# Expert gate/up weight split: shared between GpSimd and the Vector engine, and moved earlier in the shared-expert loop

A Trainium2 kernel in raw Bass, reviewed for correctness before it was run.

## The reference

~~~python
import numpy as np
import jax
import jax.numpy as jnp
def _softmax(x, axis=-1):
    return jax.nn.softmax(x, axis=axis)
def _gelu(x):
    return jax.nn.gelu(x, approximate=True)
def _silu(x):
    return jax.nn.silu(x)
def _sigmoid(x):
    return jax.nn.sigmoid(x)
def _layernorm(x, axis=-1, eps=1e-05):
    m = jnp.mean(x, axis=axis, keepdims=True)
    v = jnp.var(x, axis=axis, keepdims=True)
    return (x - m) / jnp.sqrt(v + eps)
def _scatter_add(tgt, idx, src, axis=0):
    return tgt.at[idx].add(src)
def _segment_sum(src, seg, n):
    return jax.ops.segment_sum(src, seg, n)
kernel_name = 'mk_vit_tower_cls_d1_tok_img768_r4_64a31e'
def setup_inputs(seed: int=0):
    np.random.seed(seed)
    _w = jnp.asarray
    def _rec_inputs():
        import jax
        import jax.numpy as jnp
        _rk = jax.random.key(seed)
        x = 1.64766e-05 + 1.00005 * jax.random.normal(jax.random.fold_in(_rk, 1), (4, 3, 512, 192), jnp.float32)
        cls_tok = 0.02 * jax.random.normal(jax.random.fold_in(_rk, 5), (1, 1, 192), jnp.float32)
        return (x, cls_tok)
    x, cls_tok = _rec_inputs()
    def _L0_tok_setup():
        import jax, jax.numpy as jnp
        import numpy as np
        NUM_BANDS = 6
        D_MODEL = 192
        B, N = (2, 512)
        IN_FEATURES = 3 * NUM_BANDS * 2 * D_MODEL
        key = jax.random.key(seed)
        k_xyz, k_w = jax.random.split(key)
        xyz = jax.random.normal(k_xyz, (B, 3, N, D_MODEL), dtype=jnp.float32)
        freq_bands = 2.0 ** jnp.linspace(0.0, NUM_BANDS - 1, NUM_BANDS).astype(jnp.float32)
        bound = 1.0 / np.sqrt(IN_FEATURES)
        W = jax.random.uniform(k_w, (D_MODEL, IN_FEATURES), dtype=jnp.float32, minval=-bound, maxval=bound)
        return {'xyz': xyz, 'freq_bands': freq_bands, 'W': W}
    _L0_tok_all = _L0_tok_setup()
    _L0_tok_in = {k: v for k, v in _L0_tok_all.items() if k in ('freq_bands', 'W')}
    del _L0_tok_all
    def _L0_attn_setup():
        import jax, jax.numpy as jnp
        import numpy as np
        B, L, D, M = (1, 512, 192, 64)
        key = jax.random.key(seed)
        ks = jax.random.split(key, 9)
        def w(k, shape):
            return jax.random.normal(k, shape, jnp.float32) * shape[0] ** (-0.5)
        x = jax.random.normal(ks[0], (B, L, D), jnp.float32)
        Wq = w(ks[1], (D, M))
        Wk = w(ks[2], (D, M))
        Wv = w(ks[3], (D, D))
        Wf = w(ks[4], (D, M))
        bf = jnp.zeros((M,), jnp.float32)
        Wo = w(ks[5], (D, D))
        gamma = jnp.ones((D,), jnp.float32)
        beta = jnp.zeros((D,), jnp.float32)
        return {'x': x, 'Wq': Wq, 'Wk': Wk, 'Wv': Wv, 'Wf': Wf, 'bf': bf, 'Wo': Wo, 'gamma': gamma, 'beta': beta}
    _L0_attn_all = _L0_attn_setup()
    _L0_attn_in = {k: v for k, v in _L0_attn_all.items() if k in ('Wq', 'Wk', 'Wv', 'Wf', 'bf', 'Wo', 'gamma', 'beta')}
    del _L0_attn_all
    def _L0_ffn_setup():
        import jax, jax.numpy as jnp
        import numpy as np
        B, S, D = (4, 256, 192)
        E = 8
        H = 192
        HS = 768
        TOPK_ROUTED = 2
        key = jax.random.key(seed)
        ks = jax.random.split(key, 10)
        w = lambda k, shape: jax.random.normal(k, shape, dtype=jnp.float32) * 0.02
        return {'x': jax.random.normal(ks[0], (B, S, D), dtype=jnp.float32), 'router_w': w(ks[1], (D, E)), 'w_gate': w(ks[2], (E, D, H)), 'w_up': w(ks[3], (E, D, H)), 'w_down': w(ks[4], (E, H, D)), 'ws_gate': w(ks[5], (D, HS)), 'ws_up': w(ks[6], (D, HS)), 'ws_down': w(ks[7], (HS, D)), 'sg_w': w(ks[8], (D, 1)), 'sg_b': jnp.zeros((1,), jnp.float32)}
    _L0_ffn_all = _L0_ffn_setup()
    _L0_ffn_in = {k: v for k, v in _L0_ffn_all.items() if k in ('router_w', 'w_gate', 'w_up', 'w_down', 'ws_gate', 'ws_up', 'ws_down', 'sg_w', 'sg_b')}
    del _L0_ffn_all
    return {'x': x, 'cls_tok': cls_tok, 'L0_tok_freq_bands': _L0_tok_in['freq_bands'], 'L0_tok_W': _L0_tok_in['W'], 'L0_attn_Wq': _L0_attn_in['Wq'], 'L0_attn_Wk': _L0_attn_in['Wk'], 'L0_attn_Wv': _L0_attn_in['Wv'], 'L0_attn_Wf': _L0_attn_in['Wf'], 'L0_attn_bf': _L0_attn_in['bf'], 'L0_attn_Wo': _L0_attn_in['Wo'], 'L0_attn_gamma': _L0_attn_in['gamma'], 'L0_attn_beta': _L0_attn_in['beta'], 'L0_ffn_router_w': _L0_ffn_in['router_w'], 'L0_ffn_w_gate': _L0_ffn_in['w_gate'], 'L0_ffn_w_up': _L0_ffn_in['w_up'], 'L0_ffn_w_down': _L0_ffn_in['w_down'], 'L0_ffn_ws_gate': _L0_ffn_in['ws_gate'], 'L0_ffn_ws_up': _L0_ffn_in['ws_up'], 'L0_ffn_ws_down': _L0_ffn_in['ws_down'], 'L0_ffn_sg_w': _L0_ffn_in['sg_w'], 'L0_ffn_sg_b': _L0_ffn_in['sg_b']}
def reference(x, cls_tok, L0_tok_freq_bands, L0_tok_W, L0_attn_Wq, L0_attn_Wk, L0_attn_Wv, L0_attn_Wf, L0_attn_bf, L0_attn_Wo, L0_attn_gamma, L0_attn_beta, L0_ffn_router_w, L0_ffn_w_gate, L0_ffn_w_up, L0_ffn_w_down, L0_ffn_ws_gate, L0_ffn_ws_up, L0_ffn_ws_down, L0_ffn_sg_w, L0_ffn_sg_b):
    import jax
    import jax.numpy as jnp
    def _L0_tok_ref(xyz, freq_bands, W):
        import jax, jax.numpy as jnp
        import numpy as np
        NUM_BANDS = 6
        D_MODEL = 192
        B, N = (2, 512)
        IN_FEATURES = 3 * NUM_BANDS * 2 * D_MODEL
        b, c, n, d = xyz.shape
        xb = 2.0 * jnp.pi * xyz[..., None] * freq_bands
        feat = jnp.concatenate([jnp.sin(xb), jnp.cos(xb)], axis=-1)
        feat = feat.reshape(b, n, -1)
        return jnp.einsum('bnf,of->bno', feat, W)
    def _L0_attn_ref(x, Wq, Wk, Wv, Wf, bf, Wo, gamma, beta):
        import jax, jax.numpy as jnp
        import numpy as np
        B, L, D, M = (1, 512, 192, 64)
        m_dim = Wq.shape[1]
        scale = m_dim ** (-0.5)
        q = (jax.nn.elu(x @ Wq) + 1.0) * scale
        k = jax.nn.elu(x @ Wk) + 1.0
        v = x @ Wv
        forget = jax.nn.sigmoid(x @ Wf + bf)
        log_f = jnp.log(jnp.clip(forget, 1e-06, None))
        log_f_cum = jnp.clip(jnp.cumsum(log_f, axis=1), -20.0, 20.0)
        exp_neg = jnp.exp(-log_f_cum)
        exp_pos = jnp.exp(log_f_cum)
        kv = k[..., :, None] * v[..., None, :]
        cum_kv = jnp.cumsum(exp_neg[..., None] * kv, axis=1)
        Mstate = exp_pos[..., None] * cum_kv
        z = exp_pos * jnp.cumsum(exp_neg * k, axis=1)
        numerator = jnp.einsum('blm,blmd->bld', q, Mstate)
        denominator = jnp.einsum('blm,blm->bl', q, z)[..., None] + 1e-06
        h = numerator / denominator
        mu = jnp.mean(h, axis=-1, keepdims=True)
        var = jnp.var(h, axis=-1, keepdims=True)
        normed = (h - mu) / jnp.sqrt(var + 1e-05) * gamma + beta
        return normed @ Wo
    def _L0_ffn_ref(x, router_w, w_gate, w_up, w_down, ws_gate, ws_up, ws_down, sg_w, sg_b):
        import jax, jax.numpy as jnp
        import numpy as np
        B, S, D = (4, 256, 192)
        E = 8
        H = 192
        HS = 768
        TOPK_ROUTED = 2
        probs = jax.nn.softmax(x @ router_w, axis=-1)
        gates, idx = jax.lax.top_k(probs, TOPK_ROUTED)
        gates = gates / jnp.sum(gates, axis=-1, keepdims=True)
        n_exp = router_w.shape[1]
        dense_g = jnp.sum(jax.nn.one_hot(idx, n_exp, dtype=x.dtype) * gates[..., None], axis=-2)
        g = jax.nn.silu(jnp.einsum('bsd,edh->bseh', x, w_gate))
        u = jnp.einsum('bsd,edh->bseh', x, w_up)
        expert_out = jnp.einsum('bseh,ehd->bsed', g * u, w_down)
        routed = jnp.einsum('bse,bsed->bsd', dense_g, expert_out)
        shared = jax.nn.silu(x @ ws_gate) * (x @ ws_up) @ ws_down
        alpha = jax.nn.sigmoid(x @ sg_w + sg_b)
        return alpha * shared + (1.0 - alpha) * routed
    h = _L0_tok_ref(x, L0_tok_freq_bands, L0_tok_W)
    h = jnp.concatenate([jnp.broadcast_to(cls_tok, (h.shape[0], 1, h.shape[2])), h], axis=1)
    h = h + _L0_attn_ref(_layernorm(h, axis=-1), L0_attn_Wq, L0_attn_Wk, L0_attn_Wv, L0_attn_Wf, L0_attn_bf, L0_attn_Wo, L0_attn_gamma, L0_attn_beta)
    h = h + _L0_ffn_ref(_layernorm(h, axis=-1), L0_ffn_router_w, L0_ffn_w_gate, L0_ffn_w_up, L0_ffn_w_down, L0_ffn_ws_gate, L0_ffn_ws_up, L0_ffn_ws_down, L0_ffn_sg_w, L0_ffn_sg_b)
    return h
_drawn_inputs = setup_inputs
def setup_inputs(seed=0):
    import zlib
    import numpy as np
    out = dict(_drawn_inputs(seed))
    spreads = {'L0_attn_bf': (0.0, 0.546), 'L0_attn_gamma': (1.0, 0.2), 'L0_attn_beta': (0.0, 0.1)}
    factors = {'L0_attn_Wf': 3.137,
     'L0_ffn_router_w': 8.0,
     'L0_ffn_w_gate': 8.0,
     'L0_ffn_w_up': 8.0,
     'L0_ffn_w_down': 8.0,
     'L0_ffn_ws_gate': 5.451,
     'L0_ffn_ws_up': 5.468,
     'L0_ffn_ws_down': 5.351,
     'L0_ffn_sg_w': 8.0}
    for name, (base, spread) in spreads.items():
        noise = np.random.default_rng([zlib.crc32(name.encode()), seed]).standard_normal(out[name].shape)
        drawn = base * np.exp(spread * noise) if base else spread * noise
        out[name] = jnp.asarray(drawn.astype(out[name].dtype))
    for name, factor in factors.items():
        out[name] = (out[name] * factor).astype(out[name].dtype)
    return out
~~~

## The kernel before

This version passed the check below.

Parts that the change does not touch are left out, as marked.

~~~python
from contextlib import ExitStack
import numpy as np
import concourse.bass as bass
from concourse import mybir
F32 = mybir.dt.float32
F32R = mybir.dt.float32r
BF16 = mybir.dt.bfloat16
I32 = mybir.dt.int32
ALU = mybir.AluOpType
ACT = mybir.ActivationFunctionType
AX_X = mybir.AxisListType.X
P = 128
B = 4
C3 = 3
T = 512
D = 192
DB = D - P
NF = 6
M = 64
NE = 8
HS = 768
NCS = HS // P
NT = T // P
J = C3 * D
JC = J // P
NG = 2 * JC + 1
SLOTS = 3
CLS = 2
NR = NE + 2
NTOK = B * T + CLS
NBLK = B * NT + 1
NQ = B * NCS
NQB = 20
NTILE = (2 * NTOK - NE) // P + NE
XD = D + DB
ROW = XD + 2
C_DEST, C_GATE = XD, XD + 1
GROUPS = (1, 2, 4, 5, 5, 5, 7, 5, 5)
NXS = 22
NYR = 4
EP = 4
SP_ = 2
LNS = 14
TOPS = 12
GSTEPS = 3
PSTEPS = 20
RSQRT_SEED = float(0x5F3759DF)
TWO_PI = float(np.float32(2.0 * np.pi))
HALF_PI = float(np.float32(0.5 * np.pi))
LN_EPS = 1e-5
DEN_EPS = 1e-6
MAX_ODDS = float(np.float32(1e6) - np.float32(1.0))
CLIP = 20.0
FAR = 1e30
TOK = ((0, 1), (2, 3))
DN0, RT, A0, A1, A2 = 3, 4, 5, 6, 7
XT, GU, HT, YB = (5, 6), (0, 1), 7, 2
CLS_UP = (5, 6, 7)
AV_BANK, WO_BANK = (A2, A1), (A1, A0)
Q_X1, Q_QKV, Q_V23, Q_RK3, Q_SCORES, Q_AV, Q_X2, Q_WO, Q_X3, Q_LG, Q_RK = 1, 2, 3, 4, 5, 6, 8, 9, 11, 12, 14
Q_SPLIT = (7, 10, 13, 15)
PACK = {}
for name_, cols_ in (("ident", P), ("causal", P), ("qk_a", 2 * M), ("qk_b", 2 * M), ("ff_a", 2 * M), ("ff_b", 2 * M),
                     ("v_a", D), ("v_b", D), ("neg_bf", 1), ("gb_a", 2), ("gb_b", 2), ("wr", 2 * NR), ("sgb", 1),
                     ("rank", NE), ("o_a", D), ("o_b", D), ("dest", 2 * NBLK), ("iota", NTILE)):
    PACK[name_] = (sum(n for _, n in PACK.values()), cols_)
PACKED = sum(n for _, n in PACK.values())
def build(nc, xT, wT, freqs, cls_tok, packed, wsa, wsb, wds, wea, web, wdea, wdeb, blank, slots, ydram, out):
    with ExitStack() as ctx:
        def sb(name, shape, dt=F32):
            return ctx.enter_context(nc.sbuf_tensor(name, shape, dt))
        def sem(name):
            return ctx.enter_context(nc.semaphore(name))
        with ExitStack() as first:
            w_tok = first.enter_context(nc.sbuf_tensor("w_tok", [P, NG, 2 * 3, D], F32))
            feat = first.enter_context(nc.sbuf_tensor("feat", [P, SLOTS, 6, T], F32))
            x = first.enter_context(nc.sbuf_tensor("x", [P, JC + 1, T], F32))
        e_hi, e_lo, e_b = (sb(n, [P, NE, 2 * D], F32R) for n in ("e_hi", "e_lo", "e_b"))
        sr = sb("sr", [P, 2, D])
        yr = sb("yr", [P, NYR, D])
        with ExitStack() as second:
            raw_a = second.enter_context(nc.sbuf_tensor("raw_a", [P, NE, 2 * D], F32))
            raw_b = second.enter_context(nc.sbuf_tensor("raw_b", [P, NE, 2 * D], F32))
        with ExitStack() as third:
            xs = third.enter_context(nc.sbuf_tensor("xs", [P, NXS, ROW], F32))
            wd_ea = third.enter_context(nc.sbuf_tensor("wd_ea", [P, NE, D], F32))
            wd_eb = third.enter_context(nc.sbuf_tensor("wd_eb", [P, NE, D], F32))
        yin = sb("yin", [P, 2, B, NT, D])
        pad = sb("pad", [P, SLOTS * 6 * T - 2 * B * NT * D])
        s_ring = sb("s_ring", [P, 2, T])
        hid_ring = sb("hid_ring", [P, 3, T])
        pack = sb("pack", [P, PACKED])
        def part(name, lo=0, hi=P):
            c0, n = PACK[name]
            return pack[lo:hi, c0:c0 + n]
        wqk_a, wff_a, wv_a, wo_a, gb_a = (part(n) for n in ("qk_a", "ff_a", "v_a", "o_a", "gb_a"))
        wqk_b, wff_b, wv_b, wo_b = (part(n, DB, P) for n in ("qk_b", "ff_b", "v_b", "o_b"))
        gb_b, neg_bf, sgb = part("gb_b", 0, DB), part("neg_bf"), part("sgb")
        ident, causal = part("ident"), part("causal")
        rank = part("rank")
        iota = part("iota", 0, 1)
        dest = part("dest").bitcast(I32).rearrange("p (c n) -> p c n", c=2)
        wr_raw = part("wr").rearrange("p (h n) -> p h n", h=2)
# ... lines 104 to 113 left out
        H = sb("H", [P, B, NT, D])
# ... lines 115 to 119 left out
        with nc.sbuf_tensor("r", [P, 7, T], F32) as r:
# ... lines 121 to 128 left out
        with ExitStack() as fourth:
            raw_sa = fourth.enter_context(nc.sbuf_tensor("raw_sa", [P, NCS * 2 * P], F32))
            raw_sb = fourth.enter_context(nc.sbuf_tensor("raw_sb", [P, NCS * 2 * P], F32))
# ... lines 132 to 161 left out
        ps = ctx.enter_context(nc.psum_tensor("ps", [P, 8, 512], F32))
        R_E, R_PHI, R_S, R_P, R_C, R_QK, R_K = range(7)
        at = r[:, 0:4, :]
        xt_b = r[DB:P, R_K, :]
        names = """w_small f_in ws_in wds_in wde_in cls_in blank_in split_hi split_done router_split consts_ok
# ... lines 167 to 173 left out
            g_psum u_psum silu_ready hid_ready down_ready out_ready
            eraw_in esplit_hi esplit_done rxt_psum rxh_ready rxl_ready rgu_psum rsilu_ready rhid_ready
            rht_psum rhtr_ready rdn_psum ry_ready hidt_zero
            gc_psum siluc_ready hidc_ready htc_psum htc_ready downc_ready sharedc_ready
            yc_in done_step final_ready finalc_ready out_dma clsout_dma"""
        S = {n: sem(n) for n in names.split()}
        (w_small, f_in, ws_in, wds_in, wde_in, cls_in, blank_in, split_hi, split_done, router_split, consts_ok,
# ... lines 181 to 187 left out
         g_psum, u_psum, silu_ready, hid_ready, down_ready, out_ready,
         eraw_in, esplit_hi, esplit_done, rxt_psum, rxh_ready, rxl_ready, rgu_psum, rsilu_ready, rhid_ready,
         rht_psum, rhtr_ready, rdn_psum, ry_ready, hidt_zero,
         gc_psum, siluc_ready, hidc_ready, htc_psum, htc_ready, downc_ready, sharedc_ready,
# ... lines 192 to 211 left out
        def choice(a):
            TP = width(a)[1]
            lo, hi = (NT, NT + 1) if a == 0 else (0, NT)
            return oh1[0:TP, lo:hi, :], oh2[0:TP, lo:hi, :]
        def alphas(a):
            TP = width(a)[1]
# ... lines 218 to 243 left out
        def _(sp):
# ... lines 245 to 247 left out
                    sp.dma_start(x[:, k, :], xT[b, k * P:(k + 1) * P, :]).then_inc(sem_, 16)
                else:
                    for half in range(2):
                        sp.dma_start(x[half * DB:(half + 1) * DB, k, :], xT[b, JC * P:J, :]).then_inc(sem_, 16)
            def load_wt(k):
                if k < 2 * JC:
                    j0 = (k // 2) * P
                    src = wT[j0:j0 + P, :, :].rearrange("j (c q i) o -> j c q (i o)", c=2, q=2)[:, :, k % 2, :]
                    sp.dma_start(w_tok[:, k, :, :].rearrange("p (c i) o -> p c (i o)", c=2), src).then_inc(wt_in[k], 16)
                else:
                    for half in range(2):
                        src = wT[JC * P:J, :, :].rearrange("j (c f) o -> j c f o", f=2)[:, :, half, :]
                        sp.dma_start(w_tok[half * DB:(half + 1) * DB, k, :, :], src).then_inc(wt_in[k], 16)
            for half in range(2):
                sp.dma_start(f_col[half * DB:(half + 1) * DB, :],
                             freqs[half:half + 1, :].to_broadcast([DB, NF + 3])).then_inc(f_in, 16)
            load_x(0, 0)
            load_wt(0)
            sp.dma_start(h_c[:, 0, :], cls_tok[0:1, :].to_broadcast([CLS, D])).then_inc(cls_in, 16)
            load_wt(1)
            sp.dma_start(pack[:, :], packed).then_inc(w_small, 16)
            for k in range(2, NG):
                if k % 2 == 0:
                    load_x(0, x_block(k))
                load_wt(k)
            sp.dma_start(raw_sa[:, :], wsa).then_inc(ws_in, 16)
            sp.dma_start(raw_sb[:, :], wsb).then_inc(ws_in, 16)
            def next_x(a):
                for k in range(JC + 1):
                    sp.wait_ge(r_ready, NG * a + min(2 * k + 2, NG))
                    load_x(a + 1, k)
            next_x(0)
            sp.dma_start(slots, blank).then_inc(blank_in, 16)
            sp.dma_start(w_down[:, :, :].rearrange("p c d -> p (c d)"), wds).then_inc(wds_in, 16)
            next_x(1)
            next_x(2)
            sp.wait_ge(tok_group, NG * B)
            for p in range(EP):
                cut = slice(p * NE // EP, (p + 1) * NE // EP)
                cols = slice(cut.start * 2 * D, cut.stop * 2 * D)
                sp.dma_start(raw_a[:, cut, :].rearrange("p e n -> p (e n)"), wea[:, cols]).then_inc(eraw_in, 16)
                sp.dma_start(raw_b[:, cut, :].rearrange("p e n -> p (e n)"), web[:, cols]).then_inc(eraw_in, 16)
            sp.wait_ge(esplit_done, EP)
            sp.dma_start(wd_ea[:, :, :].rearrange("p e d -> p (e d)"), wdea).then_inc(wde_in, 16)
            sp.dma_start(wd_eb[:, :, :].rearrange("p e d -> p (e d)"), wdeb).then_inc(wde_in, 16)
            sp.wait_ge(scat, scattered(B))
            s = 0
            for g, n in enumerate(GROUPS):
                if s >= NXS:
                    last = s + n - 1 - NXS
                    for i in range(NYR):
                        sp.wait_ge(yscat[i], 16 * (last // NYR + 1))
                sp.dma_start(xs[:, s % NXS:s % NXS + n, :],
                             slots[s * P:(s + n) * P, :].rearrange("(s p) c -> p s c", p=P)).then_inc(xs_in[g], 16)
                s += n
            for i in range(NYR):
                sp.wait_ge(yscat[i], 16 * len(range(i, NTILE, NYR)))
            for b in range(B):
                for c in range(2):
                    lo = c * NTOK + b * T
                    sp.dma_start(yin[:, c, b, :, :],
                                 ydram[lo:lo + T, :].rearrange("(i p) d -> p i d", p=P)).then_inc(y_in[b], 16)
            for c in range(2):
                lo = c * NTOK + B * T
                sp.dma_start(y_cls[:, c, :], ydram[lo:lo + CLS, :]).then_inc(yc_in, 16)
            def store(b):
                sp.wait_ge(final_ready, b + 1)
                sp.dma_start(out[b, 1:T + 1, :].rearrange("(i p) d -> p i d", p=P), H[:, b, :, :]).then_inc(out_dma, 16)
            for b in range(B - 1):
                store(b)
            sp.wait_ge(finalc_ready, 1)
            for b in range(B):
                sp.dma_start(out[b, 0:1, :], h_c[0:1, 0, :]).then_inc(clsout_dma, 16)
            store(B - 1)
            sp.wait_ge(out_dma, 16 * B)
            sp.wait_ge(clsout_dma, 16 * B)
        @block.gpsimd
        def _(pool):
            def rounds(a, k):
                q = NG * a + k
                if not (q < SLOTS):
                    pool.wait_ge(tok_group, q - SLOTS + 1)
                if a == 0 and k == 0:
                    pool.wait_ge(f_in, 32)
                pool.wait_ge(xc_in[x_block(k)], x_parts(k) * (a + 1))
                for i in range(3):
                    fi = f_index(k, i)
                    ins = pool.tensor_scalar(feat[:, k % SLOTS, i, :].bitcast(I32), x[:, x_block(k), :],
                                             f_col[:, fi:fi + 1], 1.0, ALU.mult, ALU.mult)
                ins.then_inc(n_ready, 1)
            def second_payload(a):
                pool.wait_ge(xn2_ready, a + 1)
                if a >= 2:
                    pool.wait_ge(scat, scattered(a - 1))
                for a_ in ((0, 1) if a == 1 else (a,)):
                    TP, nt = width(a_)[1:]
                    b0 = NBLK - 1 if a_ == 0 else (a_ - 1) * NT
                    one_, two_ = payload(a_), payload(a_, 1)
                    pool.tensor_copy(two_[:, :, 0:XD], one_[:, :, 0:XD])
                    for c, p_ in enumerate((one_, two_)):
                        ins = pool.tensor_copy(p_[:, :, C_DEST].bitcast(I32), dest[0:TP, c, b0:b0 + nt])
                ins.then_inc(payb_ready, 1)
            def scatter(a, t):
                if t == 0:
                    pool.wait_ge(blank_in, 16)
                    pool.wait_ge(payb_ready, a)
                    pool.wait_ge(gates_ready, a + 1)
                    pool.wait_ge(slots_ready, a)
                TP = CLS if t == NT else P
                for c in range(2):
                    idx = posi[0:TP, a % 2, t, c:c + 1]
                    pool.indirect_dma_start(slots, bass.IndirectOffsetOnAxis(ap=idx, axis=0),
                                            (pay_a[a % 2], pay_b)[c][0:TP, t, :], None).then_inc(scat, 16)
            def y_scatter(s):
                pool.wait_ge(ry_ready, s + 1)
                idx = xs[:, s % NXS, C_DEST:C_DEST + 1].bitcast(I32)
                pool.indirect_dma_start(ydram, bass.IndirectOffsetOnAxis(ap=idx, axis=0),
                                        yr[:, s % NYR, :], None).then_inc(yscat[s % NYR], 16)
            for b in range(B):
                for k in range(NG):
                    rounds(b, k)
                    if b >= 2:
                        if k == 1:
                            second_payload(b - 1)
                        for t in {6: (0,), 7: (1, 2), 8: (3, 4)}.get(k, ()):
                            if t < ranked(b - 1):
                                scatter(b - 1, t)
            second_payload(B - 1)
            for t in range(ranked(B - 1)):
                scatter(B - 1, t)
            second_payload(B)
            for t in range(ranked(B)):
                scatter(B, t)
            for s in range(NTILE):
                y_scatter(s)
        @block.scalar
        def _(act):
            def sines(a, k, halves=(0, 1)):
                q = NG * a + k
                if 0 in halves:
                    act.wait_ge(r_ready, q + 1)
                    act.activation(feat[:, k % SLOTS, 0:3, :], feat[:, k % SLOTS, 0:3, :], ACT.Sin,
                                   scale=TWO_PI).then_inc(sin_ready, 1)
                if 1 in halves:
                    act.activation(feat[:, k % SLOTS, 3:6, :], feat[:, k % SLOTS, 3:6, :], ACT.Sin,
                                   bias=half_pi[:, :], scale=-TWO_PI).then_inc(sin_ready, 1)
            def take_h(b):
                act.wait_ge(tok_group, NG * (b + 1))
                if b == 0:
                    act.wait_ge(split_done, SP_)
                for i in range(2):
                    ins = act.activation(H[:, b, 2 * i:2 * i + 2, :].rearrange("p a b -> p (a b)"),
                                         ps[:, TOK[b % 2][i], 0:2 * D], ACT.Copy)
                ins.then_inc(h_ready, 1)
            def attn1(a):
                W, TP, nt = width(a)
                act.wait_ge(xpose1, a + 1)
                act.activation(xt_a[:, 0:W], ps[:, A0, 0:W], ACT.Copy).then_inc(xta_ready, 1)
            def take_v(a, i):
                W, TP, nt = width(a)
                if i == 0:
                    act.wait_ge(v01_psum, a + 1)
                else:
                    act.wait_ge(v23_psum, a)
                n = min(2, nt)
                ins = act.activation(v[0:TP, 2 * i:2 * i + n, 0:D],
                                     ps[0:TP, (A1, A0)[i], 0:n * D].rearrange("p (t d) -> p t d", d=D), ACT.Copy)
                if nt == 1 or i == 1:
                    ins.then_inc(v_ready, 1)
            def odds(a):
                W, TP, nt = width(a)
                act.wait_ge(f_psum, a + 1)
                act.activation(r[:, R_S, 0:W], ps[:, A0, 0:W], ACT.Exp, bias=neg_bf[:, :],
# ... lines 421 to 477 left out
            def split_hi_piece(p):
                act.wait_ge(ws_in, 32)
                n = NCS * 2 * P // SP_
                cut, cols = slice(p * NCS // SP_, (p + 1) * NCS // SP_), slice(p * n, (p + 1) * n)
                act.activation(wa_hi[:, cut, :, :].rearrange("p c t n -> p (c t n)"), raw_sa[:, cols], ACT.Copy)
                act.activation(wb[:, cut, :, :].rearrange("p c t n -> p (c t n)"), raw_sb[:, cols],
                               ACT.Copy).then_inc(split_hi, 1)
            def expert_hi(p):
                act.wait_ge(eraw_in, 32 * EP)
                cut = slice(p * NE // EP, (p + 1) * NE // EP)
                act.activation(e_hi[:, cut, :].rearrange("p e n -> p (e n)"),
                               raw_a[:, cut, :].rearrange("p e n -> p (e n)"), ACT.Copy)
                act.activation(e_b[:, cut, :].rearrange("p e n -> p (e n)"),
                               raw_b[:, cut, :].rearrange("p e n -> p (e n)"), ACT.Copy).then_inc(esplit_hi, 1)
            def tile_high(s):
                act.wait_ge(rxt_psum, s + 1)
# ... lines 494 to 558 left out
            for q in range(NQB):
# ... lines 560 to 580 left out
                if q == Q_RK:
                    take_ranks(B)
                if q in Q_SPLIT:
                    expert_hi(Q_SPLIT.index(q))
            for i in range(NTILE + 2):
                if i < NTILE:
# ... lines 587 to 597 left out
        def _(dve):
            def layernorm(src, dst, a, which, TP, nt, done, twice=False, parts=(0, 1, 2)):
# ... lines 600 to 621 left out
                if 2 in parts:
                    for i in range(nt):
                        ins = dve.tensor_scalar(dst[0:TP, i, 0:D], src[0:TP, i, 0:D], mv[0:TP, i, 0:1],
                                                y[0:TP, i:i + 1], ALU.subtract, ALU.mult)
                        if twice:
                            ins = dve.tensor_scalar(dst[0:TP, i, D:XD], src[0:TP, i, P:D], mv[0:TP, i, 0:1],
                                                    y[0:TP, i:i + 1], ALU.subtract, ALU.mult)
                    ins.then_inc(done, 1)
            def remainders(a, k):
# ... lines 631 to 633 left out
                for i in range(3):
                    fi = f_index(k, i)
                    ins = dve.scalar_tensor_tensor(feat[:, s, i, :], x[:, x_block(k), :], f_col[:, fi:fi + 1],
                                                   feat[:, s, i, :].bitcast(I32), ALU.mult, ALU.subtract)
                ins.then_inc(r_raw, 1)
                dve.wait_ge(r_raw, q + 1)
# ... lines 640 to 741 left out
            def attn8(a):
                W, TP, nt = width(a)
                xh_a_, xl_a_, xh_b_, xl_b_ = operands(a)
                dve.wait_ge(xh_ready, a + 1)
                dve.tensor_tensor(xl_a_, ps[:, A2, 0:W], xh_a_.bitcast(F32), ALU.subtract)
                dve.tensor_tensor(xl_b_, ps[:, A1, 0:W], xh_b_.bitcast(F32), ALU.subtract).then_inc(xl_ready, 1)
            def router(a):
                W, TP, nt = width(a)
# ... lines 750 to 770 left out
                assert step[0] == TOPS
                dve.tensor_tensor(dz[0:TP, 0:nt, 0], top[0:TP, 2, 0:nt], top[0:TP, 0, 0:nt], ALU.subtract)
                dve.tensor_scalar(dz[0:TP, 0:nt, 1], lg[0:TP, 0:nt, NE], sgb[0:TP, 0:1], -1.0, ALU.add,
                                  ALU.mult).then_inc(dz_ready, 1)
# ... lines 775 to 797 left out
            def places(a, parts=(0, 1, 2)):
# ... lines 799 to 807 left out
                if 0 in parts:
# ... lines 809 to 812 left out
                    next_(dve.tensor_copy(nba[:, :], nbi[:, :]))
                    next_(dve.tensor_tensor(new[:, :], nba[:, :], nbk[:, :], ALU.subtract))
                    next_(dve.tensor_tensor_scan(incl[:, :], one[:, 0:1].to_broadcast([P, NE]), new[:, :],
                                                 nxt[:, 0:1], ALU.mult, ALU.add))
                    next_(dve.tensor_tensor(excl[:, :], incl[:, :], new[:, :], ALU.subtract))
                    dve.scalar_tensor_tensor(th[:, :], nbk[:, :], float(P), cnt[:, :], ALU.mult, ALU.subtract)
                    dve.scalar_tensor_tensor(base[:, :], cnt[:, :], -1.0, dold[:, :], ALU.add, ALU.add)
                    next_(dve.tensor_tensor(gap[:, :], excl[:, :], nbk[:, :], ALU.subtract))
                    next_(dve.scalar_tensor_tensor(dd[:, :], gap[:, :], float(P), dold[:, :], ALU.mult, ALU.subtract))
                if 1 in parts:
                    dve.tensor_tensor(slot_, rk, wide(base[:, :]), ALU.add)
# ... lines 824 to 832 left out
                    ins = dve.tensor_copy(posi[:, a % 2, 0:n, :], posf[:, 0:n, :])
                    ins.then_inc(slots_ready, 1)
                    next_(dve.tensor_copy(cnt[:, :], aft[:, :]))
                if 2 in parts:
                    wide_t = iota.unsqueeze(2).to_broadcast([1, NTILE, NE - 1])
                    firsts = excl[0:1, 1:NE].unsqueeze(1).to_broadcast([1, NTILE, NE - 1])
                    dve.tensor_copy(nbk[:, :], nba[:, :])
                    dve.tensor_copy(nxt[:, :], incl[:, NE - 1:NE])
                    dve.tensor_scalar(em_w[:, :], iota, incl[0:1, NE - 1:NE], -float(NE - 1), ALU.is_ge, ALU.mult)
                    dve.tensor_tensor(em_z[:, :, :], wide_t, firsts, ALU.is_ge)
                    next_(dve.scalar_tensor_tensor(grow[:, :], new[:, :], 0.0, dd[:, :], ALU.is_gt, ALU.mult))
                    next_(dve.tensor_tensor(dold[:, :], dold[:, :], grow[:, :], ALU.add))
                    next_(dve.tensor_reduce(em_r[:, :], em_z[:, :, :], AX_X, ALU.add))
                    next_(dve.tensor_tensor(emap[:, :], emap[:, :], em_w[:, :], ALU.add))
                    next_(dve.tensor_tensor(emap[:, :], emap[:, :], em_r[:, :], ALU.add))
                    if a == B:
                        dve.tensor_copy(emapi[:, :], emap[:, :]).then_inc(emap_ready, 1)
            def hidden(q):
                dve.wait_ge(u_psum, q + 1)
                dve.wait_ge(silu_ready, q + 1)
                if q >= 3:
                    dve.wait_ge(down_ready, q - 2)
                dve.tensor_tensor(hid_ring[:, q % 3, :], s_ring[:, q % 2, :], ps[:, shared_bank(q, 1), :],
                                  ALU.mult).then_inc(hid_ready, 1)
            def finish(f):
                dve.wait_ge(down_ready, NCS * (f + 1))
                for t in range(NT):
                    h_ = H[:, f, t, :]
                    ins = dve.scalar_tensor_tensor(h_, ps[:, DN0 + t // 2, (t % 2) * D:(t % 2 + 1) * D],
                                                   alpha[:, f * NT + t:f * NT + t + 1], h_, ALU.mult, ALU.add)
                ins.then_inc(out_ready, 1)
            def split_piece(p):
                n = NCS * 2 * P // SP_
                cut, cols = slice(p * NCS // SP_, (p + 1) * NCS // SP_), slice(p * n, (p + 1) * n)
                dve.wait_ge(split_hi, p + 1)
                dve.tensor_tensor(wa_lo[:, cut, :, :].rearrange("p c t n -> p (c t n)"), raw_sa[:, cols],
                                  wa_hi[:, cut, :, :].rearrange("p c t n -> p (c t n)").bitcast(F32), ALU.subtract)
                low = wb[DB:P, cut, :, :].rearrange("p c t n -> p (c t n)")
                dve.tensor_tensor(low, raw_sb[DB:P, cols], low.bitcast(F32), ALU.subtract).then_inc(split_done, 1)
            def expert_lo(p):
                cut = slice(p * NE // EP, (p + 1) * NE // EP)
                dve.wait_ge(esplit_hi, p + 1)
                dve.tensor_tensor(e_lo[:, cut, :].rearrange("p e n -> p (e n)"),
                                  raw_a[:, cut, :].rearrange("p e n -> p (e n)"),
                                  e_hi[:, cut, :].rearrange("p e n -> p (e n)").bitcast(F32), ALU.subtract)
                low = e_b[DB:P, cut, :].rearrange("p e n -> p (e n)")
                dve.tensor_tensor(low, raw_b[DB:P, cut, :].rearrange("p e n -> p (e n)"), low.bitcast(F32),
                                  ALU.subtract).then_inc(esplit_done, 1)
            def tile_low(s):
                dve.wait_ge(rxh_ready, s + 1)
                if s >= 2:
                    dve.wait_ge(rgu_psum, s - 1)
                dve.tensor_tensor(xlr[:, s % 2, :], ps[:, XT[s % 2], 0:2 * P], xhr[:, s % 2, :].bitcast(F32),
                                  ALU.subtract).then_inc(rxl_ready, 1)
            def tile_hidden(s):
                dve.wait_ge(rsilu_ready, s + 1)
                if s >= 2:
                    dve.wait_ge(rht_psum, s - 1)
                dve.tensor_tensor(hidt[:, s % 2, 0:D], sr[:, s % 2, :], ps[:, GU[s % 2], D:2 * D],
                                  ALU.mult).then_inc(rhid_ready, 1)
            def tile_out(s):
                dve.wait_ge(rdn_psum, s + 1)
                if s >= NYR:
                    dve.wait_ge(yscat[s % NYR], 16 * (s // NYR))
                dve.tensor_scalar(yr[:, s % NYR, :], ps[:, YB, 0:D], xs[:, s % NXS, C_GATE:C_GATE + 1], None,
                                  ALU.mult).then_inc(ry_ready, 1)
            def cls_hidden(n):
                dve.wait_ge(siluc_ready, n + 1)
                u = ps[0:CLS, CLS_UP[n], :].rearrange("p (j h m) -> p j h m", j=2, h=2)
                dve.tensor_tensor(hid_cls[:, n, :, :], s_cls[:, n, :, :], u[:, :, 1, :], ALU.mult).then_inc(hidc_ready, 1)
            def cls_hidden_t():
                dve.wait_ge(htc_psum, 1)
                dve.tensor_copy(ht_cls[:, :], ps[:, CLS_UP[0], 0:NCS * CLS]).then_inc(htc_ready, 1)
            def cls_shared():
                dve.wait_ge(downc_ready, 1)
                dve.scalar_tensor_tensor(h_c[:, 0, :], ps[0:CLS, CLS_UP[1], 0:D], alphas(0)[:, 0:1], h_c[:, 0, :],
                                         ALU.mult, ALU.add).then_inc(sharedc_ready, 1)
                dve.wait_ge(sharedc_ready, 1)
            def flat(t):
                return t.rearrange("p i d -> p (i d)")
            def combine(b):
                dve.wait_ge(y_in[b], 32)
                if b < B - 1:
                    dve.wait_ge(out_ready, b + 1)
                h_ = flat(H[:, b, :, :])
                dve.tensor_tensor(h_, h_, flat(yin[:, 0, b, :, :]), ALU.add).then_inc(done_step, 1)
                dve.wait_ge(done_step, b + 1)
# ... lines 920 to 953 left out
            dve.wait_ge(router_split, 1)
            dve.tensor_tensor(wra_lo[:, :], wr_raw[:, 0, :], wra_hi[:, :].bitcast(F32), ALU.subtract)
            dve.tensor_tensor(wrb[DB:P, :], wr_raw[DB:P, 1, :], wrb[DB:P, :].bitcast(F32),
                              ALU.subtract).then_inc(router_split, 1)
            remainders(0, 3)
            attn2(0)
# ... lines 960 to 1010 left out
            for q in range(NQB):
# ... lines 1012 to 1041 left out
                if q >= 1 and q % NCS == 0:
                    finish(q // NCS - 1)
                if q in Q_SPLIT:
                    expert_lo(Q_SPLIT.index(q))
            dve.memset(hidt[:, :, D:2 * P], 0.0).then_inc(hidt_zero, 1)
            for i in range(NTILE + 3):
# ... lines 1048 to 1073 left out
        def _(pe):
# ... lines 1075 to 1185 left out
            def router(a):
# ... lines 1187 to 1192 left out
                for i in range(nt):
                    o, c = ps[0:TP, logit_bank(a), 16 * i:16 * i + NR], slice(i * P, i * P + TP)
                    pe.matmul(o, xh_a_[:, c], wra_hi[:, :], start=True, stop=False)
                    pe.matmul(o, xh_a_[:, c], wra_lo[:, :], start=False, stop=False)
# ... lines 1197 to 1228 left out
                if i == 1 and q >= 1:
                    pe.wait_ge(silu_ready, q)
                if q in (1, 2) and bank in TOK[1]:
                    pe.wait_ge(h_ready, B)
                if NQB <= q < NQB + 2:
                    if bank == YB:
                        pe.wait_ge(ry_ready, NTILE)
                    else:
                        pe.wait_ge(rhid_ready, NTILE - (NTILE - 1 - bank) % 2)
                xh_a_, xl_a_, xh_b_, xl_b_ = operands(f + 1)
                product(ps[:, bank, :], c, i, xh_a_, xl_a_, xh_b_, xl_b_).then_inc((g_psum, u_psum)[i], 1)
            def up(q):
                up_one(q, 0)
                up_one(q, 1)
            def down(q):
                f, c = q // NCS, q % NCS
                pe.wait_ge(hid_ready, q + 1)
                if q == 0:
                    pe.wait_ge(h_ready, B)
                    pe.wait_ge(dz_ready, B)
                    pe.wait_ge(wds_in, 16)
                if c == 0 and f >= 1:
                    pe.wait_ge(out_ready, f)
                for t in range(NT):
                    ins = pe.matmul(ps[:, DN0 + t // 2, (t % 2) * D:(t % 2 + 1) * D],
                                    hid_ring[:, q % 3, t * P:(t + 1) * P], w_down[:, c, :],
                                    start=(c == 0 and t % 2 == 0), stop=(c == NCS - 1), skip_group_check=True)
                ins.then_inc(down_ready, 1)
            def tile_x(s):
                if s == sum(GROUPS[0:group_of(s)]):
                    pe.wait_ge(xs_in[group_of(s)], 16)
                if s >= 2:
                    pe.wait_ge(rxl_ready, s - 1)
                pe.transpose(ps[:, XT[s % 2], 0:P], xs[:, s % NXS, 0:P], ident)
                pe.transpose(ps[:, XT[s % 2], P:2 * P], xs[:, s % NXS, P:XD], ident).then_inc(rxt_psum, 1)
            def tile_up(s, e):
                o = ps[:, GU[s % 2], 0:2 * D]
                def of(w):
                    return w[:, bass.ds(e, 1), :].rearrange("p e n -> p (e n)")
                pe.wait_ge(rxh_ready, s + 1)
                pe.wait_ge(rxl_ready, s + 1)
                if s == 0:
                    pe.wait_ge(esplit_done, EP)
                if s >= 2:
                    pe.wait_ge(rhid_ready, s - 1)
                xh, xl = xhr[:, s % 2, :], xlr[:, s % 2, :]
                pe.matmul(o, xh[:, 0:P], of(e_hi), start=True, stop=False)
                pe.matmul(o, xh[:, 0:P], of(e_lo), start=False, stop=False)
                pe.matmul(o, xl[:, 0:P], of(e_hi), start=False, stop=False)
                pe.matmul(o, xh[:, P:2 * P], of(e_b), start=False, stop=False)
                pe.matmul(o, xl[:, P:2 * P], of(e_b), start=False, stop=True).then_inc(rgu_psum, 1)
            def tile_hidden_t(s):
                pe.wait_ge(rhid_ready, s + 1)
                if s == 0:
                    pe.wait_ge(hidt_zero, 1)
                if s >= 1:
                    pe.wait_ge(rhtr_ready, s)
                pe.transpose(ps[:, HT, 0:P], hidt[:, s % 2, 0:P], ident)
                pe.transpose(ps[:, HT, P:2 * P], hidt[:, s % 2, P:2 * P], ident).then_inc(rht_psum, 1)
            def tile_down(s, e):
                pe.wait_ge(rhtr_ready, s + 1)
                if s >= 1:
                    pe.wait_ge(ry_ready, s)
                if s == 0:
                    pe.wait_ge(wde_in, 32)
                o = ps[:, YB, 0:D]
                pe.matmul(o, htr[:, s % 2, 0:P], wd_ea[:, bass.ds(e, 1), :].rearrange("p e n -> p (e n)"),
                          start=True, stop=False)
                pe.matmul(o, htr[:, s % 2, P:2 * P], wd_eb[:, bass.ds(e, 1), :].rearrange("p e n -> p (e n)"),
                          start=False, stop=True).then_inc(rdn_psum, 1)
            def cls_up():
                pe.wait_ge(rxl_ready, NTILE)
                pe.wait_ge(rhtr_ready, NTILE)
                xh_a_, xl_a_, xh_b_, xl_b_ = operands(0)
                for n in range(3):
                    o = ps[0:CLS, CLS_UP[n], :]
                    def of(w):
                        return w[:, 2 * n:2 * n + 2, :, :].rearrange("p c t n -> p (c t n)")
                    pe.matmul(o, xh_a_, of(wa_hi), start=True, stop=False)
                    pe.matmul(o, xh_a_, of(wa_lo), start=False, stop=False)
                    pe.matmul(o, xl_a_, of(wa_hi), start=False, stop=False)
                    pe.matmul(o, xh_b_, of(wb), start=False, stop=False)
                    pe.matmul(o, xl_b_, of(wb), start=False, stop=True).then_inc(gc_psum, 1)
            def cls_hidden_t():
                pe.wait_ge(hidc_ready, 3)
# ... lines 1314 to 1419 left out
def kernel(x, cls_tok, L0_tok_freq_bands, L0_tok_W, L0_attn_Wq, L0_attn_Wk, L0_attn_Wv, L0_attn_Wf, L0_attn_bf,
# ... lines 1421 to 1432 left out
    ff = np.tile(np.asarray(L0_attn_Wf), (1, 2))
# ... lines 1434 to 1436 left out
    put("neg_bf", np.tile(np.asarray(L0_attn_bf), 2).reshape(P, 1))
# ... lines 1438 to 1477 left out
    args = [nc.dram_tensor(f"in_{n}", a.shape, mybir.dt.from_np(a.dtype), kind="ExternalInput").ap()
            for n, a in arrays.items()]
    slots = nc.dram_tensor("slots", (NTILE * P, ROW), F32, kind="Internal").ap()
    ydram = nc.dram_tensor("ydram", (2 * NTOK + NTILE * P, D), F32, kind="Internal").ap()
    out = nc.dram_tensor("out", (B, T + 1, D), F32, kind="ExternalOutput").ap()
# ... lines 1483 to 1486 left out
~~~

## The change

The routed experts' gate/up weights are split into a rounded high part and a remainder, so that fp32r matmuls keep nearly full precision. This version gives the large remainder `e_lo = raw_a - e_hi` to GpSimd, which has spare time between two scatter groups. The Vector engine keeps only the half-height remainder inside `e_b`. The four pieces also start earlier, at steps 5, 7, 9 and 11, and both consumers of `esplit_done` now wait for the increments of both engines.

~~~diff
--- before.py
+++ after.py
@@ -57,9 +57,9 @@
 XT, GU, HT, YB = (5, 6), (0, 1), 7, 2
 CLS_UP = (5, 6, 7)
 AV_BANK, WO_BANK = (A2, A1), (A1, A0)
 Q_X1, Q_QKV, Q_V23, Q_RK3, Q_SCORES, Q_AV, Q_X2, Q_WO, Q_X3, Q_LG, Q_RK = 1, 2, 3, 4, 5, 6, 8, 9, 11, 12, 14
-Q_SPLIT = (7, 10, 13, 15)
+Q_SPLIT = (5, 7, 9, 11)
 PACK = {}
 for name_, cols_ in (("ident", P), ("causal", P), ("qk_a", 2 * M), ("qk_b", 2 * M), ("ff_a", 2 * M), ("ff_b", 2 * M),
                      ("v_a", D), ("v_b", D), ("neg_bf", 1), ("gb_a", 2), ("gb_b", 2), ("wr", 2 * NR), ("sgb", 1),
                      ("rank", NE), ("o_a", D), ("o_b", D), ("dest", 2 * NBLK), ("iota", NTILE)):
@@ -286,9 +286,9 @@
                 cut = slice(p * NE // EP, (p + 1) * NE // EP)
                 cols = slice(cut.start * 2 * D, cut.stop * 2 * D)
                 sp.dma_start(raw_a[:, cut, :].rearrange("p e n -> p (e n)"), wea[:, cols]).then_inc(eraw_in, 16)
                 sp.dma_start(raw_b[:, cut, :].rearrange("p e n -> p (e n)"), web[:, cols]).then_inc(eraw_in, 16)
-            sp.wait_ge(esplit_done, EP)
+            sp.wait_ge(esplit_done, 2 * EP)
             sp.dma_start(wd_ea[:, :, :].rearrange("p e d -> p (e d)"), wdea).then_inc(wde_in, 16)
             sp.dma_start(wd_eb[:, :, :].rearrange("p e d -> p (e d)"), wdeb).then_inc(wde_in, 16)
             sp.wait_ge(scat, scattered(B))
             s = 0
@@ -362,8 +362,15 @@
                 pool.wait_ge(ry_ready, s + 1)
                 idx = xs[:, s % NXS, C_DEST:C_DEST + 1].bitcast(I32)
                 pool.indirect_dma_start(ydram, bass.IndirectOffsetOnAxis(ap=idx, axis=0),
                                         yr[:, s % NYR, :], None).then_inc(yscat[s % NYR], 16)
+            def expert_lo(p):
+                cut = slice(p * NE // EP, (p + 1) * NE // EP)
+                pool.wait_ge(esplit_hi, p + 1)
+                pool.tensor_tensor(e_lo[:, cut, :].rearrange("p e n -> p (e n)"),
+                                   raw_a[:, cut, :].rearrange("p e n -> p (e n)"),
+                                   e_hi[:, cut, :].rearrange("p e n -> p (e n)").bitcast(F32),
+                                   ALU.subtract).then_inc(esplit_done, 1)
             for b in range(B):
                 for k in range(NG):
                     rounds(b, k)
                     if b >= 2:
@@ -374,8 +381,10 @@
                                 scatter(b - 1, t)
             second_payload(B - 1)
             for t in range(ranked(B - 1)):
                 scatter(B - 1, t)
+            for p in range(EP):
+                expert_lo(p)
             second_payload(B)
             for t in range(ranked(B)):
                 scatter(B, t)
             for s in range(NTILE):
@@ -871,11 +880,8 @@
                 dve.tensor_tensor(low, raw_sb[DB:P, cols], low.bitcast(F32), ALU.subtract).then_inc(split_done, 1)
             def expert_lo(p):
                 cut = slice(p * NE // EP, (p + 1) * NE // EP)
                 dve.wait_ge(esplit_hi, p + 1)
-                dve.tensor_tensor(e_lo[:, cut, :].rearrange("p e n -> p (e n)"),
-                                  raw_a[:, cut, :].rearrange("p e n -> p (e n)"),
-                                  e_hi[:, cut, :].rearrange("p e n -> p (e n)").bitcast(F32), ALU.subtract)
                 low = e_b[DB:P, cut, :].rearrange("p e n -> p (e n)")
                 dve.tensor_tensor(low, raw_b[DB:P, cut, :].rearrange("p e n -> p (e n)"), low.bitcast(F32),
                                   ALU.subtract).then_inc(esplit_done, 1)
             def tile_low(s):
@@ -1267,9 +1273,9 @@
                     return w[:, bass.ds(e, 1), :].rearrange("p e n -> p (e n)")
                 pe.wait_ge(rxh_ready, s + 1)
                 pe.wait_ge(rxl_ready, s + 1)
                 if s == 0:
-                    pe.wait_ge(esplit_done, EP)
+                    pe.wait_ge(esplit_done, 2 * EP)
                 if s >= 2:
                     pe.wait_ge(rhid_ready, s - 1)
                 xh, xl = xhr[:, s % 2, :], xlr[:, s % 2, :]
                 pe.matmul(o, xh[:, 0:P], of(e_hi), start=True, stop=False)
~~~

## The check

The check is the build for the chip, then a run in the instruction-level simulator with its race detector on. The run must end, and the outputs must be finite and agree with the reference within bounds. The ways it can end:

A. it passes
B. a data race: two accesses to the same memory (SBUF, PSUM or DRAM) that nothing orders, a PSUM bank conflict among them
C. a semaphore race: a wait that different increments can meet, or an increment or clear that is not ordered with a wait and can change what the wait sees
D. deadlock or hang: instructions wait on each other for ever, whether the build finds the cycle, the simulator stops, or the run times out
E. NaN or inf turns up in an output or on the way
F. wrong values: finite, but they differ from the reference by more than the check allows
G. a read of memory that was never written or still holds another tile's data, or an access out of bounds
H. the build refuses the kernel: no space, an operand or instruction that the hardware rules do not allow, or a check of the builder such as low-precision accumulation
I. the chip stops the program with an error

## The review, before the run

**Semaphore counts.** `EP` is 4. The Vector engine increments `esplit_done` once per piece, and GpSimd now does the same through `for p in range(EP): expert_lo(p)`, so the total is 8. Both visible waits, on SP and on PE at `s == 0`, ask for `2 * EP` = 8. The two engines' increments are unordered, but 8 is reached only when all have fired, so no subset can satisfy a wait early. A forgotten wait at `EP` would be wrong, but none is visible. `esplit_hi` gains a second waiter, and it only counts up.

**RAW on e_hi and raw_a.** GpSimd waits `esplit_hi, p + 1`. ACT attaches that increment to the `e_b` copy, which follows the `e_hi` copy on the same in-order engine. ACT itself waited `eraw_in, 32 * EP` = 128, which equals 4 pieces × 2 DMAs × 16. GpSimd uses the same `cut` of two experts, 768 columns, in all three operands.

**Aliasing.** `e_hi`, `e_lo`, `e_b`, `sr` and `yr` take 3·12288 + 1536 + 3072 = 41472 bytes, exactly `w_tok`. GpSimd's write to `e_lo` must therefore follow PE's last read of `w_tok`. The chain is `tok_group` NG·B → SP loads → `eraw_in` → ACT → `esplit_hi`.

`raw_a` and `raw_b` lie over `feat`, and `xs` and `wd_ea` are later written over them. `xs` covers 22704 bytes, so it spans all of `raw_a`. `wd_ea` begins behind `xs`, inside `raw_b`, which ends at 24576. SP holds those DMAs behind `esplit_done` 8, so GpSimd's reads of `raw_a` are finished.

**PE reads of e_lo.** The wait at the first `tile_up` covers GpSimd's four increments, and later tiles follow in PE order.

**Deadlock.** GpSimd now blocks until ACT reaches q = 11, before `second_payload(B)` and the scatters of group B. Those scatters need ranks taken at `Q_RK` = 14 anyway. Group B−1's scatters come before the block, so pay-buffer reuse that waits on `scat` is not held up. SP waits for `scattered(B)` only after `esplit_done`, and GpSimd never waits for what SP loads next until `y_scatter`.

The Vector engine waits for ACT at the end of iterations 5, 9 and 11, which now coincide with `Q_SCORES`, `Q_WO` and `Q_X3`. A cycle would need ACT at iteration q to wait for Vector work of iteration q+1. In both visible loop bodies the split comes last, after that iteration's phases. At 11, `attn8` needs `xh_ready`; that should precede `expert_hi` on ACT, though those lines are not shown.

**Lost implicit ordering.** `esplit_done` used to imply that the Vector engine had reached q = 15; now it implies 11. Bank 5 is written by `tile_x(0)` behind `xs_in`, which follows the group-B scatters and so `gates_ready` and `slots_ready`. Bank 0 at `tile_up(0)` is guarded by `rxh_ready` and `rxl_ready`, issued after the loop. Nothing visible relied on the old timing.

**Legality.** `tensor_tensor` on GpSimd has only SBUF operands, fp32 inputs and an fp32r output. This matches the old Vector instruction except for the engine. The Trainium skill's GPSIMD Engine Reference says GpSimd cannot access PSUM and that ordinary elementwise work runs in fp32. No PSUM operand appears, and each core reads its own partitions, so no hazard between cores arises. The remaining Vector subtraction has both inputs and its output starting at partition 64.

**Numerics.** The same subtraction is rounded into the same dtype, so results should not move.

**Least trusted place.** The fp32r output from GpSimd comes first, since no other visible GpSimd instruction writes that dtype. The two-engine increments of `esplit_done` come next.

Chances: A 78%, B 4%, C 5%, D 4%, E 1%, F 2%, G 1%, H 5%, I 0%.

Forecast: A

## The result

The version passed the check. It also gave the right result on a Trainium2 chip.

## An earlier try

An earlier version of this change failed with a data race:

~~~text
RaceCondition: Serialization hazard (Pool instruction with Q7 core 4 reading SBUF partitions 64-79 then Pool instruction with Q7 core 0 reading SBUF partitions 64-79): the earlier instruction is Pool instruction #152 and engine Pool is only synchronized with Pool instructions through #143 when the current instruction issues; two Q7 cores both reading, or both writing, the same 16 SBUF partitions at the same time can corrupt data and hang the Pool engine (seen on trn2 hardware). Make the Pool engine wait for the earlier instruction's completion before it issues the current one.
Earlier instruction:
I-460 :  PL TensorTensor wait:S[esplit_hi]>=1 out=[dt.float32r@e_lo_set:[[3072, 128], [1, 768]]] in=[dt.float32@raw_a_set:[[3072, 128], [1, 768]], dt.float32@e_hi_set:[[3072, 128], [1, 768]]] op=AluOpType.subtract 
Current instruction:
I-461 :  PL TensorTensor out=[dt.float32r@e_b_set+196608:[[3072, 64], [1, 768]]] in=[dt.float32@raw_b_set+196608:[[3072, 64], [1, 768]], dt.float32@e_b_set+196608:[[3072, 64], [1, 768]]] op=AluOpType.subtract  update:S[esplit_done]++1
~~~

From that version to this one:

~~~diff
--- before.py
+++ after.py
@@ -281,19 +281,19 @@
             sp.dma_start(w_down[:, :, :].rearrange("p c d -> p (c d)"), wds).then_inc(wds_in, 16)
             next_x(1)
             next_x(2)
             sp.wait_ge(tok_group, NG * B)
             for p in range(EP):
                 cut = slice(p * NE // EP, (p + 1) * NE // EP)
                 cols = slice(cut.start * 2 * D, cut.stop * 2 * D)
                 sp.dma_start(raw_a[:, cut, :].rearrange("p e n -> p (e n)"), wea[:, cols]).then_inc(eraw_in, 16)
                 sp.dma_start(raw_b[:, cut, :].rearrange("p e n -> p (e n)"), web[:, cols]).then_inc(eraw_in, 16)
-            sp.wait_ge(esplit_done, EP)
+            sp.wait_ge(esplit_done, 2 * EP)
             sp.dma_start(wd_ea[:, :, :].rearrange("p e d -> p (e d)"), wdea).then_inc(wde_in, 16)
             sp.dma_start(wd_eb[:, :, :].rearrange("p e d -> p (e d)"), wdeb).then_inc(wde_in, 16)
             sp.wait_ge(scat, scattered(B))
             s = 0
             for g, n in enumerate(GROUPS):
                 if s >= NXS:
                     last = s + n - 1 - NXS
                     for i in range(NYR):
                         sp.wait_ge(yscat[i], 16 * (last // NYR + 1))
@@ -361,23 +361,21 @@
             def y_scatter(s):
                 pool.wait_ge(ry_ready, s + 1)
                 idx = xs[:, s % NXS, C_DEST:C_DEST + 1].bitcast(I32)
                 pool.indirect_dma_start(ydram, bass.IndirectOffsetOnAxis(ap=idx, axis=0),
                                         yr[:, s % NYR, :], None).then_inc(yscat[s % NYR], 16)
             def expert_lo(p):
                 cut = slice(p * NE // EP, (p + 1) * NE // EP)
                 pool.wait_ge(esplit_hi, p + 1)
                 pool.tensor_tensor(e_lo[:, cut, :].rearrange("p e n -> p (e n)"),
-                                  raw_a[:, cut, :].rearrange("p e n -> p (e n)"),
-                                  e_hi[:, cut, :].rearrange("p e n -> p (e n)").bitcast(F32), ALU.subtract)
-                low = e_b[DB:P, cut, :].rearrange("p e n -> p (e n)")
-                pool.tensor_tensor(low, raw_b[DB:P, cut, :].rearrange("p e n -> p (e n)"), low.bitcast(F32),
-                                  ALU.subtract).then_inc(esplit_done, 1)
+                                   raw_a[:, cut, :].rearrange("p e n -> p (e n)"),
+                                   e_hi[:, cut, :].rearrange("p e n -> p (e n)").bitcast(F32),
+                                   ALU.subtract).then_inc(esplit_done, 1)
             for b in range(B):
                 for k in range(NG):
                     rounds(b, k)
                     if b >= 2:
                         if k == 1:
                             second_payload(b - 1)
                         for t in {6: (0,), 7: (1, 2), 8: (3, 4)}.get(k, ()):
                             if t < ranked(b - 1):
                                 scatter(b - 1, t)
@@ -874,18 +872,24 @@
                 ins.then_inc(out_ready, 1)
             def split_piece(p):
                 n = NCS * 2 * P // SP_
                 cut, cols = slice(p * NCS // SP_, (p + 1) * NCS // SP_), slice(p * n, (p + 1) * n)
                 dve.wait_ge(split_hi, p + 1)
                 dve.tensor_tensor(wa_lo[:, cut, :, :].rearrange("p c t n -> p (c t n)"), raw_sa[:, cols],
                                   wa_hi[:, cut, :, :].rearrange("p c t n -> p (c t n)").bitcast(F32), ALU.subtract)
                 low = wb[DB:P, cut, :, :].rearrange("p c t n -> p (c t n)")
                 dve.tensor_tensor(low, raw_sb[DB:P, cols], low.bitcast(F32), ALU.subtract).then_inc(split_done, 1)
+            def expert_lo(p):
+                cut = slice(p * NE // EP, (p + 1) * NE // EP)
+                dve.wait_ge(esplit_hi, p + 1)
+                low = e_b[DB:P, cut, :].rearrange("p e n -> p (e n)")
+                dve.tensor_tensor(low, raw_b[DB:P, cut, :].rearrange("p e n -> p (e n)"), low.bitcast(F32),
+                                  ALU.subtract).then_inc(esplit_done, 1)
             def tile_low(s):
                 dve.wait_ge(rxh_ready, s + 1)
                 if s >= 2:
                     dve.wait_ge(rgu_psum, s - 1)
                 dve.tensor_tensor(xlr[:, s % 2, :], ps[:, XT[s % 2], 0:2 * P], xhr[:, s % 2, :].bitcast(F32),
                                   ALU.subtract).then_inc(rxl_ready, 1)
             def tile_hidden(s):
                 dve.wait_ge(rsilu_ready, s + 1)
                 if s >= 2:
@@ -1037,18 +1041,20 @@
                     attn8(B)
                 if q == Q_LG:
                     router(B)
                     gates(B)
                 if q == Q_RK:
                     places(B, [0, 1])
                     places(B, [2])
                 if q >= 1 and q % NCS == 0:
                     finish(q // NCS - 1)
+                if q in Q_SPLIT:
+                    expert_lo(Q_SPLIT.index(q))
             dve.memset(hidt[:, :, D:2 * P], 0.0).then_inc(hidt_zero, 1)
             for i in range(NTILE + 3):
                 if i < NTILE:
                     tile_low(i)
                 if 1 <= i < NTILE + 1:
                     tile_hidden(i - 1)
                 if i >= 3:
                     tile_out(i - 3)
             hidden(NQB)
@@ -1262,19 +1268,19 @@
                 pe.transpose(ps[:, XT[s % 2], 0:P], xs[:, s % NXS, 0:P], ident)
                 pe.transpose(ps[:, XT[s % 2], P:2 * P], xs[:, s % NXS, P:XD], ident).then_inc(rxt_psum, 1)
             def tile_up(s, e):
                 o = ps[:, GU[s % 2], 0:2 * D]
                 def of(w):
                     return w[:, bass.ds(e, 1), :].rearrange("p e n -> p (e n)")
                 pe.wait_ge(rxh_ready, s + 1)
                 pe.wait_ge(rxl_ready, s + 1)
                 if s == 0:
-                    pe.wait_ge(esplit_done, EP)
+                    pe.wait_ge(esplit_done, 2 * EP)
                 if s >= 2:
                     pe.wait_ge(rhid_ready, s - 1)
                 xh, xl = xhr[:, s % 2, :], xlr[:, s % 2, :]
                 pe.matmul(o, xh[:, 0:P], of(e_hi), start=True, stop=False)
                 pe.matmul(o, xh[:, 0:P], of(e_lo), start=False, stop=False)
                 pe.matmul(o, xl[:, 0:P], of(e_hi), start=False, stop=False)
                 pe.matmul(o, xh[:, P:2 * P], of(e_b), start=False, stop=False)
                 pe.matmul(o, xl[:, P:2 * P], of(e_b), start=False, stop=True).then_inc(rgu_psum, 1)
             def tile_hidden_t(s):
~~~

## Which parts matter

Each of these was run through the same check:

- the change without its part at lines 290 to 290 (from `sp.wait_ge(esplit_done, EP)`) of the kernel before: failed with a semaphore race ("SemaphoreRace: Pool (I-464) increments semaphore 178:esplit_done from 4 to 5 and is not ordered after SP (I-119)'s wait for it >= 4, which can be met by DVE (I-2667) (incremented it to 4) and also by this update: on hardware the wait may pass after either.")
- the change without its part at lines 1271 to 1271 (from `pe.wait_ge(esplit_done, EP)`) of the kernel before: passed the check

## Why

The version holds for two reasons. Every subtraction that GpSimd now runs is full-height, and SP's wait counts every increment from both engines.

**Consecutive GpSimd instructions.** In the earlier try, GpSimd also took the remainder on `e_b[DB:P, ...]`. The detector stopped it on I-460 and I-461. Both belong to the first piece, since I-460 carries the wait `esplit_hi>=1` and I-461's offset, 196608 = 64·3072, holds no column offset.

I-460 covers 128 partitions, so Q7 core 4 reads partitions 64-79. I-461 starts at partition 64, and there core 0 reads those same partitions. Nothing made GpSimd wait for the first before issuing the second.

The present version moves the lower-half instruction to the Vector engine. All four `pool.tensor_tensor` calls now span 128 partitions from partition 0, so the same core meets the same partitions each time. Putting the second subtraction back on GpSimd without a completion wait brings the hazard back.

**Two engines on one semaphore.** GpSimd and the Vector engine each increment `esplit_done` `EP` = 4 times, so the total is 8. The line `sp.wait_ge(esplit_done, 2 * EP)` passes only when all eight have fired, whatever their interleaving. With that wait left at `EP`, the run failed with a semaphore race: the Vector engine can bring the count to 4, and GpSimd's increment from 4 to 5 is not ordered with the wait.

**Overlaid memory.** `xs` is 22·258·4 = 22704 bytes and lies over all of `raw_a` (12288 bytes) and most of `raw_b`. `wd_ea` begins behind `xs`, inside the end of `raw_b` at 24576. SP issues the DMAs into `wd_ea`, `wd_eb` and `xs` after its wait for 8, so the reads of `raw_a` by GpSimd and of `raw_b` by the Vector engine are over.

`e_lo` lies over `w_tok`. The chain to GpSimd's write runs from `tok_group` at `NG * B`, through `eraw_in` at 128, to `esplit_hi`.

**The two engines side by side.** GpSimd reads `raw_a` and `e_hi` and writes `e_lo`. The Vector engine reads `raw_b` and updates `e_b`. They share no bytes, and each waits for `esplit_hi, p + 1`. ACT attaches that increment to the `e_b` copy, the second of its two copies.

**PE's reads.** With PE's wait left at `EP`, the check still passed, and the code shows why. `tile_up(0)` needs `rxh_ready`. That needs `rxt_psum`, which PE increments in `tile_x(0)` after waiting for `xs_in[0]`. SP issues that load after its own wait for 8, so all eight increments precede PE's wait. PE's new count states the intent but is not what carries the order here. Lowering both waits together was not run.

**Progress.** In code order, GpSimd issues the scatters of group `B - 1`, then runs `expert_lo`, then `second_payload(B)`. Its last piece waits for ACT at step 11. The group-`B` scatters also depend on `gates_ready` and `slots_ready`, whose Vector phases stand at `Q_LG` = 12 and `Q_RK` = 14. The run ended, so no cycle of waits stopped it.

**What stays open.** The runs do not separate the new `Q_SPLIT` values from the rest; the old values with the new division of work were not run. The earlier try was stopped by the detector, and no run of it on a chip is shown. How GpSimd rounds into fp32r was not inspected by itself; only the final outputs were compared.

## On a chip

The version gave the right result on a Trainium2 chip, but that does not exhaust the interleavings of GpSimd and the Vector engine. The Trainium skill's SBUF page says a Vector instruction with two SBUF inputs contends with a GpSimd instruction that reads SBUF, so the two halves of the split may block each other. That concerns time, and no timing is shown.

## The review in hindsight

The forecast was right. The deciding steps were counting 4 + 4 increments against SP's wait for 8, and placing the loads of `xs` and `wd_ea` over `raw_a` and `raw_b` behind that wait. The run with SP's wait left at `EP` confirms that this line carries the change.

Two closings were weaker than they read. "A forgotten wait at `EP` would be wrong" was said of any wait on `esplit_done`. For PE it does not hold: that variant passed, because `xs_in`, `rxt_psum` and `rxh_ready` already put PE behind SP's wait. Following what `tile_up(0)` needs would have shown it before any run.

The clause "each core reads its own partitions, so no hazard between cores arises" reached a true result without naming the condition it rests on. The earlier try's message shows core 0 reading partitions 64-79 in an instruction that starts at partition 64. What keeps the four pieces clear of that hazard among themselves is that every GpSimd piece starts at partition 0 with full height. The review noted that the lower half stayed on the Vector engine, but tied that only to operand starts there.

The place named as least trusted, the fp32r output from GpSimd, gave no trouble. The second place named, increments from two engines, is where the run with SP's wait left at `EP` failed.

## What to carry to other kernels

When elementwise work moves to GpSimd, compare the start partitions of GpSimd instructions that no completion wait separates: a full-height one followed by one starting at partition 64 made two Q7 cores read the same partitions and needs a completion wait. When a second engine begins to increment a semaphore, raise each wait that must see all the work to the sum of both engines' increments, since a partial count can be met in more than one way. Then trace which wait really orders each consumer; one wait may already stand behind another, as PE's did here.
